# Two-layer deformable attention transformer with learned relative-position bias

A Trainium2 kernel in raw Bass, and a series of changes to it. Each change is traced through the code, then its result is given.

The kernel runs two layers over two images as four segments. Each segment has four head pairs, and the attention scores of each pair are built in two half-image phases. `plan()` gives every planned stage a step from -1 to `LAST_STEP`, and TensorE, ScalarE and VectorE each walk these steps with their own instruction stream, while the sync engine moves data and GPSIMD sets initial values. Matmul results go to PSUM, either into tile pairs that `ring()` hands out or into the two `scores` tiles. Explicit semaphores order everything: `pair_filled` and `pair_emptied` count the fills and releases of each pair, and named semaphores such as `logs_ready` or `max_widened` guard SBUF buffers. Inside one engine, `ordered` makes an instruction finish before the next is issued.

## The inputs

The reference program's inputs, by name, type and shape:

~~~text
x: float32 [2, 128, 32, 32]
L0_conv_bn1_g: float32 [128]
L0_conv_bn1_b: float32 [128]
L0_conv_bn2_g: float32 [128]
L0_conv_bn2_b: float32 [128]
L0_conv_qw: float32 [8, 16, 16]
L0_conv_kw: float32 [8, 16, 16]
L0_conv_vw: float32 [8, 16, 16]
L0_conv_out_w: float32 [128, 128]
L0_conv_out_b: float32 [128]
L0_conv_off_dw_w: float32 [16, 1, 6, 6]
L0_conv_off_dw_b: float32 [16]
L0_conv_off_pw_w: float32 [2, 16]
L0_conv_cpb_w1: float32 [2, 32]
L0_conv_cpb_b1: float32 [32]
L0_conv_cpb_w2: float32 [32, 32]
L0_conv_cpb_b2: float32 [32]
L0_conv_cpb_w3: float32 [32, 1]
L0_conv_cpb_b3: float32 [1]
L0_conv_mlp_w1: float32 [512, 128]
L0_conv_mlp_b1: float32 [512]
L0_conv_mlp_w2: float32 [128, 512]
L0_conv_mlp_b2: float32 [128]
L1_conv_bn1_g: float32 [128]
L1_conv_bn1_b: float32 [128]
L1_conv_bn2_g: float32 [128]
L1_conv_bn2_b: float32 [128]
L1_conv_qw: float32 [8, 16, 16]
L1_conv_kw: float32 [8, 16, 16]
L1_conv_vw: float32 [8, 16, 16]
L1_conv_out_w: float32 [128, 128]
L1_conv_out_b: float32 [128]
L1_conv_off_dw_w: float32 [16, 1, 6, 6]
L1_conv_off_dw_b: float32 [16]
L1_conv_off_pw_w: float32 [2, 16]
L1_conv_cpb_w1: float32 [2, 32]
L1_conv_cpb_b1: float32 [32]
L1_conv_cpb_w2: float32 [32, 32]
L1_conv_cpb_b2: float32 [32]
L1_conv_cpb_w3: float32 [32, 1]
L1_conv_cpb_b3: float32 [1]
L1_conv_mlp_w1: float32 [512, 128]
L1_conv_mlp_b1: float32 [512]
L1_conv_mlp_w2: float32 [128, 512]
L1_conv_mlp_b2: float32 [128]
~~~

## The kernel

This version passes the check below. Parts that the changes do not touch are left out, as marked.

~~~python
from contextlib import ExitStack
import numpy as np
import concourse.bass as bass
from concourse import mybir
F32 = mybir.dt.float32
F32R = mybir.dt.float32r
BF16 = mybir.dt.bfloat16
ALU = mybir.AluOpType
ACT = mybir.ActivationFunctionType
AX_X = mybir.AxisListType.X
LAYERS, B, C, H, W = 2, 2, 128, 32, 32
G, DH = 8, 16
HW = H * W
KS, DF = 6, 4
HD = WD = 8
NKV = HD * WD
HID = 32
FF = 4 * C
OFF_SCALE = 4.0
EPS = 1e-05
PAD = H + 2
SEGS = LAYERS * B
PAIRS = G // 2
UNITS = SEGS * PAIRS
ROWS = CT = 4
STRIDES = 8
PHASES = 2 * UNITS
UNIT_STEPS = 2 * STRIDES
SEG_STEPS = PAIRS * UNIT_STEPS
ALL_STEPS = SEGS * SEG_STEPS
HALF = HW // 2
CHUNKS = HW // 128
MLP_PARTS = FF // 128
UPS = MLP_PARTS // 2
H1_BUFS = 3
H2_BUFS = 2
RING = 3
PRODUCTS = ((0, 0), (0, 1), (0, 2), (1, 0), (1, 1), (2, 0))
FY_ROWS = len(PRODUCTS) * CT
BIAS_ROWS = (FY_ROWS, FY_ROWS + 1, FY_ROWS + 2)
VEC = ["bn1_g", "bn1_b", "bn2_g", "bn2_b", "out_b", "mlp_b2", "dw_b", "w1x", "w1y", "b1", "b3"]
# ... lines 42 to 47 left out
WCOLS = _at
MLP_AT = COLS["mlp_w1"][0]
EARLY = COLS["qw"][1]
CONST, _at = {}, 0
for _name, _n in [("ident", 128), ("gridq", W), ("gridkv", 2), ("neg_x", 1), ("neg_y", CHUNKS), ("ones", 32), ("own", 2),
                  ("part", 3), ("is_bias", 1), ("own_key", 128)]:
    CONST[_name] = (_at, _at + _n)
    _at += _n
CCOLS = _at
BEFORE_SLOTS = {
    ("dve", "norm1", 0): 28, ("pe", "q", 0): 28, ("act", "q_out", 0): 28, ("dve", "conv_products", 0): 31,
    ("dve", "conv_products", 1): 32,
    ("pe", "image_t", 0): 30, ("act", "image_t_out", 0): 30, ("dve", "conv_sum", 0): 33,
    ("dve", "conv_sum", 1): 34, ("act", "conv_gelu", 0): 33, ("pe", "offset", 0): 35,
    ("act", "offset_tanh", 0): 35, ("dve", "positions", 0): 38, ("pe", "spread", 0): 37,
    ("act", "features", 0): 37, ("act", "spread_out", 0): 37, ("dve", "features_sign", 0): 40,
    ("act", "distances", 0): 39, ("act", "distances", 1): 40, ("act", "distances", 2): 41,
    ("act", "distances", 3): 42, ("dve", "hats", 0): 43, ("dve", "hats", 1): 45,
    ("dve", "hat_products", 0): 46, ("dve", "hat_products", 1): 47, ("pe", "sample", 0): 48, ("dve", "sample_out", 0): 50,
    ("pe", "keys_values", 0): 51, ("act", "keys_values_out", 0): 51,
}
AFTER_SLOTS = {
    ("pe", "attend", 0): 5, ("act", "attend_out", 0): 5, ("dve", "reciprocal", 0): 9, ("dve", "divide", 0): 12,
    ("pe", "project", 0): 12, ("dve", "residual1", 0): 14, ("pe", "mlp_up", 0): 14, ("act", "mlp_gelu", 0): 14,
    ("pe", "mlp_up", 1): 15, ("act", "mlp_gelu", 1): 15, ("pe", "mlp_down", 0): 17, ("dve", "residual2", 0): 19,
}
SOFTMAX_SLOTS = {("pe", "scores_t"): 2, ("dve", "score_max"): 4, ("act", "widen_max"): 3,
                 ("pe", "max_off"): 4, ("act", "exp"): 4}
TERMS_SLOT = 12
PROLOGUE = {
    "pe": ["q", "image_t", "offset", "spread", "u_rows"],
    "act": ["q_out", "image_t_out", "conv_gelu", "offset_tanh", "features", "spread_out"] + ["distances"] * 4,
    "dve": ["norm1", "w1y_rows", "conv_products", "conv_products", "conv_sum", "conv_sum", "positions", "features_sign",
            "fy_weights", "hats", "hats", "hidden_terms"],
}
LATE_SLOTS = {("dve", "hat_products", 0): 2, ("dve", "hat_products", 1): 2,
              ("pe", "sample", 0): 3, ("dve", "sample_out", 0): 4, ("pe", "keys_values", 0): 5,
              ("act", "keys_values_out", 0): 5}
LAST = 2 * SEGS - 1
PART = HALF // 2
TAIL_SLOTS = {
    ("dve", "invert_last", 0): 8, ("pe", "project_last", 0): 8, ("dve", "invert_last", 1): 9, ("pe", "project_last", 1): 10,
    ("dve", "residual1_last", 0): 10, ("pe", "up_last", 0): 11, ("act", "gelu_last", 0): 11,
    ("dve", "residual1_last", 1): 12, ("pe", "up_last", 1): 12, ("act", "gelu_last", 1): 12,
    ("pe", "down_last", 0): 13, ("dve", "residual2_last", 0): 13, ("pe", "down_last", 1): 14,
    ("dve", "residual2_last", 1): 14,
}
QK_STRIDE = 6
def plan():
    at = {e: {} for e in ("pe", "act", "dve")}
    parts = {}
    for (engine, stage, part) in list(BEFORE_SLOTS) + list(AFTER_SLOTS):
        parts[engine, stage] = max(parts.get((engine, stage), 0), part + 1)
    def put(engine, step, stage, n):
        at[engine].setdefault(step, []).append((stage, n))
    for engine, stages in PROLOGUE.items():
        for k, stage in enumerate(stages):
            put(engine, -1, stage, stages[:k].count(stage))
    for (engine, stage, n), step in LATE_SLOTS.items():
        put(engine, step, stage, n)
    put("pe", 20, "u_rows", 1)
    put("dve", 21, "fy_weights", 1)
    for half in range(2 * SEGS):
        end = SEG_STEPS * (half // 2 + 1) - STRIDES * (1 - half % 2)
        for (engine, stage, part), step in AFTER_SLOTS.items():
            if half < LAST or stage == "attend":
                put(engine, end + step, stage, parts[engine, stage] * half + part)
    for (engine, stage, part), step in TAIL_SLOTS.items():
        put(engine, ALL_STEPS + step, stage, part)
    for phase in range(PHASES):
        for (engine, stage), step in SOFTMAX_SLOTS.items():
            put(engine, STRIDES * (phase + 1) + step, stage, phase)
    for unit in range(1, UNITS):
        put("dve", UNIT_STEPS * (unit - 1) + TERMS_SLOT, "hidden_terms", unit)
    for seg in range(1, SEGS):
        for (engine, stage, part), step in BEFORE_SLOTS.items():
            put(engine, SEG_STEPS * (seg - 1) + step, stage, parts[engine, stage] * seg + part)
    return at
PLAN = plan()
LAST_STEP = max(max(at) for at in PLAN.values())
RELEASES = {"up_last": MLP_PARTS, "spread": 2, "keys_values": 5, "attend": 2, "mlp_up": 2}
RING_STAGES = ("u_rows", "q", "image_t", "offset", "spread", "sample", "keys_values", "scores_t", "attend",
# ... lines 130 to 133 left out
    def fill(stage, n):
        pair = free.pop(0)
        before = emptied[pair]
        filled[pair] += 1
        emptied[pair] += RELEASES.get(stage, 1)
        place[stage, n] = (pair, filled[pair], before, emptied[pair])
        return pair
# ... lines 141 to 153 left out
PLACE = ring()
def build(nc, x_in, consts, weights, x_out, features_dram, fy_dram, reciprocals_dram):
    with ExitStack() as ctx:
        def sb(name, shape, dt=F32):
            return ctx.enter_context(nc.sbuf_tensor(name, shape, dt))
        def ps(name, n):
            return ctx.enter_context(nc.psum_tensor(name, [128, n], F32))
        def sem(name):
            return ctx.enter_context(nc.semaphore(name))
# ... lines 163 to 212 left out
        setup_done = sem("setup_done")
        borders_zeroed = sem("borders_zeroed")
        ones_set = sem("ones_set")
        ones_stored = sem("ones_stored")
        xn_ready = sem("xn_ready")
        conv_multiplied = [sem(f"conv_multiplied{k}") for k in range(2)]
        conv_ready = sem("conv_ready")
        gelu_ready = sem("gelu_ready")
        pos_ready = sem("pos_ready")
        logs_ready = sem("logs_ready")
        feat_ready = sem("feat_ready")
        feat_stored = sem("feat_stored")
        fy_ready = sem("fy_ready")
        fy_stored = sem("fy_stored")
        hats_ready = sem("hats_ready")
        hat_x_ready = sem("hat_x_ready")
        bilinear_ready = [sem(f"bilinear_ready{k}") for k in range(2)]
        distances_ready = sem("distances_ready")
        feat_loaded = [sem(f"feat_loaded{p}") for p in range(2)]
# ... lines 232 to 262 left out
        def w(l, name):
            a, b = COLS[name]
            return wts[l][:, a:b]
        def cst(name):
            a, b = CONST[name]
            return const[:, a:b]
        def bank(h):
            return slice(HALF * h, HALF * (h + 1))
        def last(part):
            return slice(HALF + PART * part, HALF + PART * (part + 1))
        def part_of(part):
            return slice(PART * part, PART * (part + 1))
        def pair_of(stage, n):
            return pairs[PLACE[stage, n][0]]
        def wait_filled(engine, stage, n):
            pair, filled, _, _ = PLACE[stage, n]
            engine.wait_ge(pair_filled[pair], filled)
        def wait_emptied(engine, stage, n):
            pair, _, _, emptied = PLACE[stage, n]
            engine.wait_ge(pair_emptied[pair], emptied)
        def conv_product(engine, seg, oy):
            q = qpad[seg % 2][:]
            taps = w(seg // B, "dw_w").rearrange("p (a k) -> p a k", a=1).broadcast_to([128, WD, KS * KS])\
                .rearrange("p o (a b) -> p o a b", a=KS)
            window = bass.AP(tensor=q.tensor, offset=q.offset + DF * oy * PAD,
                             ap=[q.ap[0], [DF, WD], [PAD, KS], [1, KS]])
            out = conv_prod[:, WD * oy:WD * (oy + 1)].rearrange("p o (a b) -> p o a b", a=KS)
            return engine.tensor_tensor(out, window, taps, ALU.mult)
        block = ctx.enter_context(nc.Block())
        @block.sync
        def _(sp):
# ... lines 294 to 307 left out
            def store_features(seg):
                sp.wait_ge(feat_ready, seg + 1)
                sp.dma_start(features_dram[seg].rearrange("c u k q -> k (c u) q"), feat[:]).then_inc(feat_stored, 16)
            def store_fy(seg, parts):
                for k, (part, _) in enumerate(PRODUCTS):
                    if part in parts:
                        sp.wait_ge(fy_ready, 3 * seg + part + 1)
                        sp.dma_start(fy_dram[seg, k], fy_part[part][:].rearrange("p u q -> p (u q)")).then_inc(fy_stored, 16)
            def load_features(unit):
                seg, pair, p = unit // PAIRS, unit % PAIRS, unit % 2
                sp.wait_ge(feat_stored, 16 * (seg + 1))
                if unit == 1:
                    sp.wait_ge(terms_ready, 2)
                if unit >= 2:
                    sp.wait_ge(h1_ready, UNIT_STEPS * (unit - 1))
# ... lines 323 to 340 left out
            def store_out(half):
                b, h = half // 2 % B, half % 2
                wait_emptied(sp, "mlp_down", half)
                sp.dma_start(x_out[b][:, bank(h)], x[b][:, bank(h)]).then_inc(out_stored, 16)
            sp.dma_start(x[0][:], x_in[0]).then_inc(x_loaded[0], 16)
# ... lines 346 to 368 left out
            store_out(2 * (SEGS - B) + 1)
            invert_sums(LAST - 1)
            store_out(LAST - 1)
            for part in range(2):
                sp.wait_ge(last_out_ready, part + 1)
                sp.dma_start(x_out[B - 1][:, last(part)], x[B - 1][:, last(part)]).then_inc(out_stored, 16)
            sp.wait_ge(out_stored, 16 * (2 * B + 1))
        @block.gpsimd
        def _(pool):
            for p in range(2):
                pool.memset(qpad[p][:], 0.0).then_inc(borders_zeroed, 1)
            pool.memset(fy[0][:], 1.0).then_inc(ones_set, 1)
        @block.scalar
        def _(act):
            def relu2(g, j):
                wait_filled(act, "z", 2 * g + j)
                if g >= H2_BUFS:
                    act.wait_ge(bias_added, g - H2_BUFS + 1 + j)
                emptied("z", 2 * g + j, act.activation(h2[j][g % H2_BUFS][:].rearrange("p r n -> p (r n)"),
                                                       pair_of("z", 2 * g + j)[:], ACT.Relu))
            def copy_scores(phase):
                unit, h = phase // 2, phase % 2
                seg = unit // PAIRS
                act.wait_ge(bias_added, STRIDES * (phase + 1) + 1)
                act.wait_ge(qk_added, phase + 1)
                if seg:
                    wait_filled(act, "attend", 2 * (seg - 1) + h)
                act.activation(probs[:, unit % PAIRS, bank(h)], scores[phase % 2][:], ACT.Identity, bias=w(seg // B, "b3"))\
                    .then_inc(scores_copied, 1)
            def ordered(ins):
                ordered.n += 1
                ins.then_inc(act_order, 1)
                act.wait_ge(act_order, ordered.n)
            ordered.n = 0
            def emptied(stage, n, ins):
                ins.then_inc(pair_emptied[PLACE[stage, n][0]], 1)
            def q_out(seg):
                if seg < 2:
                    act.wait_ge(borders_zeroed, 2)
                wait_filled(act, "q", seg)
                inner = qpad[seg % 2][:, 1:H + 1, 1:W + 1]
                emptied("q", seg, act.activation(inner, pair_of("q", seg)[:].rearrange("p (y x) -> p y x", y=H), ACT.Copy))
            def image_t_out(seg):
                wait_filled(act, "image_t", seg)
                emptied("image_t", seg, act.activation(image_t[:].rearrange("p k c -> p (k c)"), pair_of("image_t", seg)[:],
                                                       ACT.Copy))
            def conv_gelu(seg):
                act.wait_ge(conv_ready, 2 * (seg + 1))
                act.activation(conv_act[:], conv[:], ACT.Gelu, bias=w(seg // B, "dw_b")).then_inc(gelu_ready, 1)
            def offset_tanh(seg):
                wait_filled(act, "offset", seg)
                emptied("offset", seg, act.activation(tanh[:].rearrange("p c u -> p (c u)"),
                                                      pair_of("offset", seg)[:, 0:2 * PAIRS], ACT.Tanh))
            def features(seg):
                act.wait_ge(pos_ready, seg + 1)
                ordered(act.activation(pos_abs[:], pos[:], ACT.Abs))
                if seg:
                    act.wait_ge(feat_stored, 16 * seg)
                    act.wait_ge(fy_ready, 3 * seg)
                act.activation(pos_sign[:], pos[:], ACT.Sign).then_inc(logs_ready, 1)
                act.activation(pos_log[:], pos_abs[:], ACT.Ln, bias=1.0).then_inc(logs_ready, 1)
            def spread_out(seg):
                wait_filled(act, "spread", seg)
                here = pair_of("spread", seg)
                emptied("spread", seg, act.activation(hat_x[:], here[:, bank(0)], ACT.Abs, bias=cst("neg_x")))
                emptied("spread", seg, act.activation(key_y, here[:, bank(1)], ACT.Copy))
            def distances(n):
                wait_emptied(act, "spread", n // 4)
                for k in (2 * (n % 4), 2 * (n % 4) + 1):
                    act.activation(hat_y[:, k], key_y, ACT.Abs, bias=cst("neg_y")[:, k:k + 1]).then_inc(distances_ready, 1)
            def attend_out(half):
                wait_filled(act, "attend", half)
                here, h = pair_of("attend", half), half % 2
                emptied("attend", half, act.activation(att_den[:, bank(h)], here[:, bank(0)], ACT.Copy))
                emptied("attend", half, act.activation(att_sum[:, bank(h)], here[:, bank(1)], ACT.Copy))
            def keys_values_out(seg):
                wait_filled(act, "keys_values", seg)
                here = pair_of("keys_values", seg)
                for u in range(PAIRS):
                    rows = slice(32 * u, 32 * (u + 1))
                    emptied("keys_values", seg, act.activation(keys_t[seg % 2][rows, u], here[rows, 0:128], ACT.Copy,
                                                               scale=DH ** -0.5))
                emptied("keys_values", seg, act.activation(values[seg % 2][:], here[:, HALF:HALF + C], ACT.Copy))
            def widen_max(phase):
                wait_emptied(act, "scores_t", phase)
                if phase:
                    act.wait_ge(max_taken_off, phase)
                act.activation(neg_max_wide[:], neg_max[phase % 2][:].unsqueeze(2).broadcast_to([128, CHUNKS, NKV]), ACT.Copy)\
                    .then_inc(max_widened, 1)
            def exp(phase):
                unit, h = phase // 2, phase % 2
                act.wait_ge(max_taken_off, phase + 1)
                act.activation(probs[:, unit % PAIRS, bank(h)], scores[phase % 2][:], ACT.Exp, bias=w(unit // PAIRS // B, "b3"))\
                    .then_inc(exp_ready, 1)
            def mlp_gelu(n):
                half, part = n // UPS, n % UPS
                wait_filled(act, "mlp_up", n)
                for k in range(2):
                    c = 2 * part + k
                    emptied("mlp_up", n, act.activation(mlp_h[:, c, bank(half % 2)], pair_of("mlp_up", n)[:, bank(k)], ACT.Gelu,
                                                        bias=w(half // 2 // B, "mlp_b1")[:, c:c + 1]))
            def gelu_last(part):
                for c in range(MLP_PARTS):
                    act.wait_ge(last_up, MLP_PARTS * part + c // 2 * 2 + 2)
                    emptied("up_last", part, act.activation(mlp_h[:, c, last(part)], pair_of("up_last", part)[:, PART * c:PART * (c + 1)],
                                                            ACT.Gelu, bias=w(LAYERS - 1, "mlp_b1")[:, c:c + 1]))
            stages = {"q_out": q_out, "gelu_last": gelu_last, "image_t_out": image_t_out, "conv_gelu": conv_gelu,
                      "offset_tanh": offset_tanh, "features": features, "spread_out": spread_out,
                      "distances": distances, "attend_out": attend_out,
                      "keys_values_out": keys_values_out, "exp": exp, "widen_max": widen_max,
                      "mlp_gelu": mlp_gelu}
            act.wait_ge(setup_done, 1)
            ordered(act.activation(conv_act[:, 0:1], keys_t[0][:, 0, 0:1], ACT.Gelu))
            act.wait_ge(const_loaded, 16)
            act.wait_ge(early_loaded[0], 16)
            for name, n in PLAN["act"][-1]:
                stages[name](n)
            for g in range(LAST_STEP + 1):
                if g == SEG_STEPS // 2:
# ... lines 488 to 497 left out
        def _(dve):
            def ordered(ins):
                ordered.n += 1
                ins.then_inc(dve_order, 1)
                dve.wait_ge(dve_order, ordered.n)
            ordered.n = 0
            def emptied(stage, n, ins):
                ins.then_inc(pair_emptied[PLACE[stage, n][0]], 1)
            def first_layer(g):
# ... lines 507 to 509 left out
                if g % UNIT_STEPS == 0:
                    dve.wait_ge(terms_ready, 2 * (unit + 1))
                ys = slice(H // 2 * h, H // 2 * (h + 1))
                dve.tensor_tensor(h1[g % H1_BUFS][:].rearrange("p c (y x) -> p c y x", x=W),
# ... lines 514 to 516 left out
            def norm1(seg):
# ... lines 518 to 520 left out
                else:
                    for h in range(2):
                        wait_emptied(dve, "mlp_down", 2 * (seg - B) + h)
                if seg:
                    dve.wait_ge(distances_ready, CHUNKS * seg)
                dve.tensor_scalar(xn[:], x[b][:], scale[:, l, 0:1], w(l, "bn1_b"), ALU.mult, ALU.add)\
                    .then_inc(xn_ready, 1)
            def conv_products(n):
                seg, part = n // 2, n % 2
                wait_emptied(dve, "q", seg)
                for oy in range(HD // 2 * part, HD // 2 * (part + 1)):
                    conv_product(dve, seg, oy).then_inc(conv_multiplied[part], 1)
            def conv_sum(n):
                seg, part = n // 2, n % 2
                dve.wait_ge(conv_multiplied[part], HD // 2 * (seg + 1))
                if seg >= 1:
                    dve.wait_ge(gelu_ready, seg)
                s = slice(NKV // 2 * part, NKV // 2 * (part + 1))
                dve.tensor_reduce(conv[:, s], conv_prod[:, s], AX_X, ALU.add).then_inc(conv_ready, 1)
            def positions(seg):
                wait_emptied(dve, "offset", seg)
                if seg >= 1:
                    wait_filled(dve, "spread", seg - 1)
                    dve.wait_ge(logs_ready, 2 * seg)
                for xy in range(2):
                    ordered(dve.tensor_scalar(coord[:, 0, PAIRS * xy:PAIRS * (xy + 1)], tanh[:, xy], OFF_SCALE,
                                              cst("gridkv")[:, xy:xy + 1], ALU.mult, ALU.add))
                ordered(dve.tensor_scalar(coord[:, 1], coord[:, 0], 2.0, 1.0 / (HD - 1), ALU.mult, ALU.mult))
                ordered(dve.tensor_scalar(coord[:, 2], coord[:, 1], -1.0, None, ALU.add))
                ordered(dve.tensor_scalar(coord[:, 1], coord[:, 2], 1.0, W / 2.0, ALU.add, ALU.mult))
                ordered(dve.tensor_scalar(coord[:, 3], coord[:, 1], -0.5, None, ALU.add))
                dve.tensor_tensor(pos[:], cst("gridq").unsqueeze(1).broadcast_to([128, 2 * PAIRS, W]),
                                  coord[:, 2].unsqueeze(2).broadcast_to([128, 2 * PAIRS, W]), ALU.subtract)\
                    .then_inc(pos_ready, 1)
            def features_sign(seg):
                dve.wait_ge(logs_ready, 2 * (seg + 1))
                dve.tensor_tensor(feat[:], pos_sign[:], pos_log[:], ALU.mult).then_inc(feat_ready, 1)
                dve.wait_ge(feat_ready, seg + 1)
                if seg:
                    dve.wait_ge(fy_stored, 16 * len(PRODUCTS) * seg)
                y = feat[:, PAIRS:2 * PAIRS]
                dve.tensor_copy(fy_part[0][:], y).then_inc(fy_ready, 1)
                dve.wait_ge(fy_ready, 3 * seg + 1)
                ordered(dve.tensor_tensor(fy_rest[:], y, fy_part[0][:], ALU.subtract))
                dve.tensor_copy(fy_part[1][:], fy_rest[:]).then_inc(fy_ready, 1)
                dve.wait_ge(fy_ready, 3 * seg + 2)
                dve.tensor_tensor(fy_part[2][:], fy_rest[:], fy_part[1][:], ALU.subtract).then_inc(fy_ready, 1)
            def w1y_rows(l):
                dve.wait_ge(late_loaded[l], 16)
                if l:
                    wait_filled(dve, "u_rows", l - 1)
                dve.tensor_scalar(w1y_of_key[:], cst("own_key"), w(l, "w1y"), None, ALU.mult).then_inc(w1y_ready, 1)
            def fy_weights(l):
                wait_filled(dve, "u_rows", l)
                ins = dve.scalar_tensor_tensor(out=u_full[:], in0=w(l, "b2_row"), scalar=cst("is_bias"),
# ... lines 576 to 585 left out
                dve.scalar_tensor_tensor(out=u_rows[l][:], in0=u_part[2][:], scalar=cst("part")[:, 2:3], in1=u_rest[:],
                                         op0=ALU.mult, op1=ALU.add).then_inc(u_ready, 1)
                if l == 0:
                    w1y_rows(1)
            def hats(n):
                dve.wait_ge(distances_ready, CHUNKS // 2 * (n + 1))
                if n % 2 == 0:
                    dve.tensor_scalar(hat_x[:], hat_x[:], 1.0, 1.0, ALU.min, ALU.subtract).then_inc(hat_x_ready, 1)
                    dve.wait_ge(hat_x_ready, n // 2 + 1)
                y = hat_y[:, 4 * (n % 2):4 * (n % 2) + 4]
                dve.tensor_scalar(y, y, 1.0, 1.0, ALU.min, ALU.subtract).then_inc(hats_ready, 1)
            def hat_products(n):
                seg, part = n // 2, n % 2
                dve.wait_ge(hats_ready, 2 * seg + 1 + part)
                for k in range(CHUNKS // 2 * part, CHUNKS // 2 * (part + 1)):
                    dve.tensor_tensor(bilinear[:, k], hat_y[:, k], hat_x[:], ALU.mult).then_inc(bilinear_ready[part], 1)
            def sample_out(seg):
                wait_filled(dve, "sample", seg)
                if seg >= 1:
                    wait_filled(dve, "keys_values", seg - 1)
                emptied("sample", seg, dve.tensor_tensor(
                    sampled[:], pair_of("sample", seg)[:, 0:128].rearrange("p (h k) -> p h k", h=2),
                    cst("own").unsqueeze(2).broadcast_to([128, 2, NKV]), ALU.mult))
            def hidden_terms(unit):
                l, p = unit // PAIRS // B, unit % 2
                dve.wait_ge(feat_loaded[p], 16 * ROWS * (unit // 2 + 1))
                dve.tensor_scalar(hx[p], hx[p], w(l, "w1x"), w(l, "b1"), ALU.mult, ALU.add).then_inc(terms_ready, 1)
                dve.tensor_scalar(hy[p], hy[p], w(l, "w1y"), -1.0, ALU.mult, ALU.mult).then_inc(terms_ready, 1)
            def score_max(phase):
                wait_filled(dve, "scores_t", phase)
                if phase >= 2:
                    dve.wait_ge(max_widened, phase - 1)
                emptied("scores_t", phase, dve.tensor_reduce(
                    neg_max[phase % 2][:], pair_of("scores_t", phase)[:, 0:HALF].rearrange("p (n j) -> p n j", j=NKV), AX_X,
                    ALU.max, negate=True))
            def reciprocal(half):
                dve.wait_ge(sums_packed, 16 * (half + 1))
                dve.reciprocal(packed_sums[:], packed_sums[:]).then_inc(reciprocal_ready, 1)
            def divide(half):
                here = bank(half % 2)
                dve.wait_ge(reciprocals_spread, 16 * (half + 1))
                wait_emptied(dve, "attend", half)
                if half // 2 + 1 < SEGS:
                    dve.wait_ge(distances_ready, CHUNKS * (half // 2 + 2))
                dve.tensor_tensor(attended[:, here], att_sum[:, here], att_den[:, here], ALU.mult).then_inc(attended_ready, 1)
            def residual1(half):
                l, b, here = half // 2 // B, half // 2 % B, bank(half % 2)
                wait_filled(dve, "project", half)
                emptied("project", half, dve.scalar_tensor_tensor(
                    out=x[b][:, here], in0=pair_of("project", half)[:, 0:HALF], scalar=w(l, "out_b"), in1=x[b][:, here],
                    op0=ALU.add, op1=ALU.add))
                wait_emptied(dve, "project", half)
                dve.tensor_scalar(xn2[:, here], x[b][:, here], scale[:, l, 1:2], w(l, "bn2_b"), ALU.mult, ALU.add)\
                    .then_inc(xn2_ready, 1)
            def residual2(half):
                l, b, here = half // 2 // B, half // 2 % B, bank(half % 2)
                wait_filled(dve, "mlp_down", half)
                emptied("mlp_down", half, dve.scalar_tensor_tensor(
                    out=x[b][:, here], in0=pair_of("mlp_down", half)[:, 0:HALF], scalar=w(l, "mlp_b2"), in1=x[b][:, here],
                    op0=ALU.add, op1=ALU.add))
            def invert_last(part):
                here = pair_of("attend", LAST)
                dve.wait_ge(last_sums_ready, 1)
                dve.reciprocal(att_den[:, last(part)], here[:, part_of(part)]).then_inc(last_inverted, 1)
                dve.wait_ge(last_inverted, part + 1)
                wait_filled(dve, "attend", LAST)
                emptied("attend", LAST, dve.tensor_tensor(attended[:, last(part)], here[:, last(part)], att_den[:, last(part)],
                                                          ALU.mult))
            def residual1_last(part):
                dve.wait_ge(last_projected, part + 1)
                here = x[B - 1][:, last(part)]
                ordered(dve.scalar_tensor_tensor(out=here, in0=scores[part][:, 0:PART], scalar=w(LAYERS - 1, "out_b"),
                                                 in1=here, op0=ALU.add, op1=ALU.add))
                dve.tensor_scalar(xn2[:, last(part)], here, scale[:, LAYERS - 1, 1:2], w(LAYERS - 1, "bn2_b"), ALU.mult, ALU.add)\
                    .then_inc(last_xn2_ready, 1)
            def residual2_last(part):
                dve.wait_ge(last_down, part + 1)
                here = x[B - 1][:, last(part)]
                dve.scalar_tensor_tensor(out=here, in0=scores[part][:, 0:PART], scalar=w(LAYERS - 1, "mlp_b2"),
                                         in1=here, op0=ALU.add, op1=ALU.add).then_inc(last_out_ready, 1)
            def set_up(l):
                dve.wait_ge(early_loaded[l], 16)
                for k, name in ((0, "bn1_g"), (1, "bn2_g")):
                    ordered(dve.tensor_scalar(scale[:, l, k:k + 1], w(l, name), float(1.0 / np.sqrt(1.0 + EPS)), None,
                                              ALU.mult))
# ... lines 671 to 690 left out
        def _(pe):
            def key_rows(r):
                return slice(32 * r, 32 * (r + 1))
            def z_of(g, r):
                return pair_of("z", 2 * g + r // 2)[:, bank(r % 2)]
            def correction(g, r, **flags):
                unit, h, t = g // UNIT_STEPS, g // STRIDES % 2, g % STRIDES
                y = fy[unit // PAIRS % 2][key_rows(r), t, unit % PAIRS, H // 2 * h:H // 2 * (h + 1)]
                return pe.matmul(z_of(g, r), u_rows[unit // PAIRS // B][key_rows(r)],
                                 y.unsqueeze(2).broadcast_to([32, H // 2, W]), **flags)
# ... lines 701 to 737 left out
            def queries_keys(phase):
                unit, h = phase // 2, phase % 2
                seg, u = unit // PAIRS, unit % PAIRS
                wait_emptied(pe, "keys_values", seg)
                for c in range(CT):
                    k = slice(32 * c, 32 * (c + 1))
# ... lines 744 to 747 left out
            def turn(stage, n):
                pair, _, before, _ = PLACE[stage, n]
                if before:
                    pe.wait_ge(pair_emptied[pair], before)
            def filled(stage, n, ins):
                ins.then_inc(pair_filled[PLACE[stage, n][0]], 1)
            def u_of_layer(l):
                pe.wait_ge(late_loaded[l], 16)
                pe.wait_ge(w1y_ready, l + 1)
                turn("u_rows", l)
                filled("u_rows", l, pe.matmul(pair_of("u_rows", l)[:, 0:128], w1y_of_key[:], w(l, "w2"), start=True, stop=True))
            def q(seg):
                pe.wait_ge(xn_ready, seg + 1)
                turn("q", seg)
                for h in range(2):
                    ins = pe.matmul(pair_of("q", seg)[:, bank(h)], w(seg // B, "qw"), xn[:, bank(h)], start=True, stop=True)
                filled("q", seg, ins)
            def image_transpose(seg):
                turn("image_t", seg)
                for k in range(CHUNKS):
                    s = slice(128 * k, 128 * (k + 1))
                    ins = pe.transpose(pair_of("image_t", seg)[:, s], xn[:, s], cst("ident"))
                filled("image_t", seg, ins)
            def offset(seg):
                pe.wait_ge(gelu_ready, seg + 1)
                turn("offset", seg)
                pw = w(seg // B, "pw").rearrange("p (h n) -> p h n", h=2)
                for h in range(2):
                    ins = pe.matmul(pair_of("offset", seg)[NKV * h:NKV * (h + 1), 0:2 * PAIRS], conv_act[:], pw[:, h],
                                    start=True, stop=True)
                filled("offset", seg, ins)
            def spread(seg):
                pe.wait_ge(pos_ready, seg + 1)
                turn("spread", seg)
                for n in range(2 * PAIRS):
                    ins = pe.matmul(pair_of("spread", seg)[:, 128 * n:128 * (n + 1)],
                                    coord[:, 3, n:n + 1].broadcast_to([128, 128]), cst("ident"), start=True, stop=True)
                filled("spread", seg, ins)
            def sample(seg):
                wait_emptied(pe, "image_t", seg)
                for k in range(2):
                    pe.wait_ge(bilinear_ready[k], 4 * (seg + 1))
# ... lines 790 to 795 left out
                filled("sample", seg, ins)
            def keys_values(seg):
                wait_emptied(pe, "sample", seg)
                turn("keys_values", seg)
                s = sampled[:].rearrange("p h k -> p (h k)")
                here = pair_of("keys_values", seg)
                pe.matmul(here[:, 0:128], w(seg // B, "kw"), s, start=True, stop=True)
                filled("keys_values", seg, pe.matmul(here[:, HALF:HALF + C], s, w(seg // B, "vw"), start=True, stop=True))
            def scores_transpose(phase):
                unit, h = phase // 2, phase % 2
                pe.wait_ge(scores_copied, phase + 1)
                turn("scores_t", phase)
                for k in range(CHUNKS // 2):
                    s = slice(128 * k, 128 * (k + 1))
                    ins = pe.transpose(pair_of("scores_t", phase)[:, s], probs[:, unit % PAIRS, bank(h)][:, s], cst("ident"))
                filled("scores_t", phase, ins)
            def max_off(phase):
                pe.wait_ge(max_widened, phase + 1)
                for k in range(CHUNKS // 2):
                    ins = pe.matmul(scores[phase % 2][:, 128 * k:128 * (k + 1)],
                                    neg_max_wide[:, 2 * k:2 * (k + 1)].rearrange("p n j -> p (n j)"),
                                    ident_r[:], start=False, stop=True, skip_group_check=True)
                ins.then_inc(max_taken_off, 1)
            def attend(half):
                seg, h = half // 2, half % 2
                pe.wait_ge(exp_ready, 2 * PAIRS * (seg + 1) - 1 + h)
# ... lines 822 to 828 left out
                filled("attend", half, ins)
            def project(half):
                pe.wait_ge(attended_ready, half + 1)
                turn("project", half)
                filled("project", half, pe.matmul(pair_of("project", half)[:, 0:HALF], w(half // 2 // B, "out_w"),
                                                  attended[:, bank(half % 2)], start=True, stop=True))
            def mlp_up(n):
                half, part = n // UPS, n % UPS
                pe.wait_ge(xn2_ready, half + 1)
                turn("mlp_up", n)
                for k in range(2):
                    c = 2 * part + k
                    ins = pe.matmul(pair_of("mlp_up", n)[:, bank(k)], w(half // 2 // B, "mlp_w1")[:, 128 * c:128 * (c + 1)],
                                    xn2[:, bank(half % 2)], start=True, stop=True)
                filled("mlp_up", n, ins)
            def mlp_down(half):
                turn("mlp_down", half)
                for part in range(UPS):
                    wait_emptied(pe, "mlp_up", UPS * half + part)
                for c in range(MLP_PARTS):
                    ins = pe.matmul(pair_of("mlp_down", half)[:, 0:HALF], w(half // 2 // B, "mlp_w2")[:, 128 * c:128 * (c + 1)],
                                    mlp_h[:, c, bank(half % 2)], start=c == 0, stop=c == MLP_PARTS - 1)
                filled("mlp_down", half, ins)
            def project_last(part):
                pair, _, _, emptied = PLACE["attend", LAST]
                pe.wait_ge(pair_emptied[pair], emptied - 1 + part)
                pe.wait_ge(exp_ready, PHASES - 1 + part)
                pe.matmul(scores[part][:, 0:PART], w(LAYERS - 1, "out_w"), attended[:, last(part)], start=True, stop=True,
                          skip_group_check=True).then_inc(last_projected, 1)
            def up_last(part):
                pe.wait_ge(last_xn2_ready, part + 1)
                turn("up_last", part)
                for c in range(MLP_PARTS):
                    pe.matmul(pair_of("up_last", part)[:, PART * c:PART * (c + 1)], w(LAYERS - 1, "mlp_w1")[:, 128 * c:128 * (c + 1)],
                              xn2[:, last(part)], start=True, stop=True, skip_group_check=True).then_inc(last_up, 1)
            def down_last(part):
                pair, _, _, emptied = PLACE["up_last", part]
                for c in range(MLP_PARTS):
                    pe.wait_ge(pair_emptied[pair], emptied - MLP_PARTS + 1 + c)
                    ins = pe.matmul(scores[part][:, 0:PART], w(LAYERS - 1, "mlp_w2")[:, 128 * c:128 * (c + 1)],
                                    mlp_h[:, c, last(part)], start=c == 0, stop=c == MLP_PARTS - 1, skip_group_check=True)
                ins.then_inc(last_down, 1)
            stages = {"project_last": project_last, "up_last": up_last, "down_last": down_last, "u_rows": u_of_layer, "q": q, "image_t": image_transpose, "offset": offset, "spread": spread,
                      "sample": sample, "keys_values": keys_values, "scores_t": scores_transpose, "max_off": max_off,
                      "attend": attend, "project": project, "mlp_up": mlp_up, "mlp_down": mlp_down}
            pe.wait_ge(const_loaded, 16)
            pe.wait_ge(early_loaded[0], 16)
            for name, n in PLAN["pe"][-1]:
                stages[name](n)
            pe.wait_ge(setup_done, 1)
            for g in range(LAST_STEP + 1):
                if g == SEG_STEPS // 2:
                    pe.wait_ge(early_loaded[1], 16)
                    pe.wait_ge(late_loaded[1], 16)
                if g <= ALL_STEPS:
                    corrections(g)
                if g < ALL_STEPS:
                    layer2(g)
                for name, n in PLAN["pe"].get(g, []):
# ... lines 888 to 892 left out
def lay_out_weights(get):
    out = np.zeros((128, WCOLS), np.float32)
    def put(name, a):
        lo, hi = COLS[name]
        out[:, lo:hi] = np.reshape(a, (128, hi - lo))
    for name in ("bn1_g", "bn1_b", "bn2_g", "bn2_b", "out_b", "mlp_b2"):
        put(name, get(name))
    put("dw_b", np.tile(get("off_dw_b"), G))
    put("w1x", np.tile(get("cpb_w1")[0], ROWS))
    put("w1y", np.tile(get("cpb_w1")[1], ROWS))
    put("b1", np.tile(get("cpb_b1"), ROWS))
    put("b2_row", np.broadcast_to(np.tile(get("cpb_b2"), CT), (128, 128)))
    put("b3", np.tile(get("cpb_b3"), 128))
    put("mlp_b1", get("mlp_b1").reshape(MLP_PARTS, 128).T)
    put("dw_w", np.tile(get("off_dw_w").reshape(DH, KS * KS), (G, 1)))
# ... lines 908 to 932 left out
    def put(name, a):
        lo, hi = CONST[name]
        out[:, lo:hi] = a
# ... lines 936 to 953 left out
def kernel(**inputs):
# ... lines 955 to 962 left out
    args = [nc.dram_tensor(n, a.shape, F32, kind="ExternalInput").ap() for n, a in arrays.items()]
    out = nc.dram_tensor("out_dram", (B, C, HW), F32, kind="ExternalOutput").ap()
    features = nc.dram_tensor("features_dram", (SEGS, 2, PAIRS, 2 * NKV, W), F32, kind="Internal").ap()
    fy_rows = nc.dram_tensor("fy_dram", (SEGS, 8, 128, PAIRS * H), BF16, kind="Internal").ap()
    reciprocals = nc.dram_tensor("reciprocals_dram", (2 * SEGS, G, HALF), F32, kind="Internal").ap()
# ... lines 968 to 971 left out
~~~

## The check

Each version is built for the chip and then run in the instruction-level simulator with its race detector on. The run must end, and the outputs must be finite and agree with the reference within bounds. A version can fail by a data race (a PSUM bank conflict among them), a semaphore race, a deadlock, NaN or inf, wrong values, a read of memory that it has not written, or a refusal by the build. The simulator fills memory that was never written with NaN and refuses most reads of bytes that still belong to an earlier tile.

## Change 1, to the kernel above

This one passes the check and is taken as given; a later change starts from it.

~~~diff
--- before.py
+++ after.py
@@ -219,6 +219,8 @@
         conv_ready = sem("conv_ready")
         gelu_ready = sem("gelu_ready")
         pos_ready = sem("pos_ready")
+        coord_ready = sem("coord_ready")
+        first_abs_ready = sem("first_abs_ready")
         logs_ready = sem("logs_ready")
         feat_ready = sem("feat_ready")
         feat_stored = sem("feat_stored")
@@ -375,6 +377,13 @@
             sp.wait_ge(out_stored, 16 * (2 * B + 1))
         @block.gpsimd
         def _(pool):
+            def widen_max(phase):
+                wait_emptied(pool, "scores_t", phase)
+                if phase:
+                    pool.wait_ge(max_taken_off, phase)
+                pool.tensor_copy(neg_max_wide[:], neg_max[phase % 2][:].unsqueeze(2).broadcast_to([128, CHUNKS, NKV]))\
+                    .then_inc(max_widened, 1)
+            stages = {"widen_max": widen_max}
             for p in range(2):
                 pool.memset(qpad[p][:], 0.0).then_inc(borders_zeroed, 1)
             pool.memset(fy[0][:], 1.0).then_inc(ones_set, 1)
~~~

## Change 2, on top of change 1

~~~diff
--- before.py
+++ after.py
@@ -71,7 +71,7 @@
     ("pe", "project", 0): 12, ("dve", "residual1", 0): 14, ("pe", "mlp_up", 0): 14, ("act", "mlp_gelu", 0): 14,
     ("pe", "mlp_up", 1): 15, ("act", "mlp_gelu", 1): 15, ("pe", "mlp_down", 0): 17, ("dve", "residual2", 0): 19,
 }
-SOFTMAX_SLOTS = {("pe", "scores_t"): 2, ("dve", "score_max"): 4, ("act", "widen_max"): 3,
+SOFTMAX_SLOTS = {("pe", "scores_t"): 2, ("dve", "score_max"): 4, ("pool", "widen_max"): 3,
                  ("pe", "max_off"): 4, ("act", "exp"): 4}
 TERMS_SLOT = 12
 PROLOGUE = {
@@ -94,7 +94,7 @@
 }
 QK_STRIDE = 6
 def plan():
-    at = {e: {} for e in ("pe", "act", "dve")}
+    at = {e: {} for e in ("pe", "act", "dve", "pool")}
     parts = {}
     for (engine, stage, part) in list(BEFORE_SLOTS) + list(AFTER_SLOTS):
         parts[engine, stage] = max(parts.get((engine, stage), 0), part + 1)
@@ -219,8 +219,6 @@
         conv_ready = sem("conv_ready")
         gelu_ready = sem("gelu_ready")
         pos_ready = sem("pos_ready")
-        coord_ready = sem("coord_ready")
-        first_abs_ready = sem("first_abs_ready")
         logs_ready = sem("logs_ready")
         feat_ready = sem("feat_ready")
         feat_stored = sem("feat_stored")
@@ -387,6 +385,9 @@
             for p in range(2):
                 pool.memset(qpad[p][:], 0.0).then_inc(borders_zeroed, 1)
             pool.memset(fy[0][:], 1.0).then_inc(ones_set, 1)
+            for g in range(LAST_STEP + 1):
+                for name, n in PLAN["pool"].get(g, []):
+                    stages[name](n)
         @block.scalar
         def _(act):
             def relu2(g, j):
@@ -484,7 +485,7 @@
             stages = {"q_out": q_out, "gelu_last": gelu_last, "image_t_out": image_t_out, "conv_gelu": conv_gelu,
                       "offset_tanh": offset_tanh, "features": features, "spread_out": spread_out,
                       "distances": distances, "attend_out": attend_out,
-                      "keys_values_out": keys_values_out, "exp": exp, "widen_max": widen_max,
+                      "keys_values_out": keys_values_out, "exp": exp,
                       "mlp_gelu": mlp_gelu}
             act.wait_ge(setup_done, 1)
             ordered(act.activation(conv_act[:, 0:1], keys_t[0][:, 0, 0:1], ACT.Gelu))
~~~

The change plans `widen_max` on a new "pool" engine, runs it in the GPSIMD block, takes it out of ScalarE's stages and drops two semaphores. Two things are to be checked: whether `neg_max` and `neg_max_wide` are each protected by a semaphore on both sides of the GPSIMD copy, and whether every planned stage is found in the `stages` table of its engine.

`score_max(p)` on VectorE writes `neg_max[p % 2]` and raises the pair's `pair_emptied`; the GPSIMD copy reads it after `wait_emptied(pool, "scores_t", phase)`. From phase 2 on, `score_max(p)` waits for p - 1 increments of `max_widened`. These are copies 0 to p - 2, the last being the previous reader of that buffer. `neg_max_wide` is a single buffer. Copy p waits for `max_taken_off` at p, raised by the fourth matmul of `max_off(p - 1)`. The TensorE page of the Trainium skill says matmuls complete in program order, so all four reads are over. `max_off(p)` waits for p + 1 in `max_widened`, so it reads a finished copy.

`plan()` gives "pool" only `widen_max`, at steps 8(p + 1) + 3 for 32 phases: 11 to 259, inside a loop that ends at `LAST_STEP`, 270. GPSIMD's `stages` holds that name, and ScalarE's twelve planned stages are all in its own table.

Ahead of the copies GPSIMD has only three memsets without waits, and each copy carries the waits it had on ScalarE, so no circle of waits arises.

Verdict: it passes the check.

Result: the version passed the check.

## Change 3, on top of change 2

~~~diff
--- before.py
+++ after.py
@@ -219,6 +219,8 @@
         conv_ready = sem("conv_ready")
         gelu_ready = sem("gelu_ready")
         pos_ready = sem("pos_ready")
+        coord_ready = sem("coord_ready")
+        first_abs_ready = sem("first_abs_ready")
         logs_ready = sem("logs_ready")
         feat_ready = sem("feat_ready")
         feat_stored = sem("feat_stored")
@@ -430,12 +432,15 @@
                 emptied("offset", seg, act.activation(tanh[:].rearrange("p c u -> p (c u)"),
                                                       pair_of("offset", seg)[:, 0:2 * PAIRS], ACT.Tanh))
             def features(seg):
-                act.wait_ge(pos_ready, seg + 1)
-                ordered(act.activation(pos_abs[:], pos[:], ACT.Abs))
                 if seg:
+                    act.wait_ge(pos_ready, seg + 1)
+                    ordered(act.activation(pos_abs[:], pos[:], ACT.Abs))
                     act.wait_ge(feat_stored, 16 * seg)
                     act.wait_ge(fy_ready, 3 * seg)
-                act.activation(pos_sign[:], pos[:], ACT.Sign).then_inc(logs_ready, 1)
+                    act.activation(pos_sign[:], pos[:], ACT.Sign).then_inc(logs_ready, 1)
+                else:
+                    ordered(act.activation(conv_act[:, 0:1], cst("ones")[:, 0:1], ACT.Ln, bias=1.0))
+                    act.wait_ge(first_abs_ready, 1)
                 act.activation(pos_log[:], pos_abs[:], ACT.Ln, bias=1.0).then_inc(logs_ready, 1)
             def spread_out(seg):
                 wait_filled(act, "spread", seg)
@@ -459,12 +464,6 @@
                     emptied("keys_values", seg, act.activation(keys_t[seg % 2][rows, u], here[rows, 0:128], ACT.Copy,
                                                                scale=DH ** -0.5))
                 emptied("keys_values", seg, act.activation(values[seg % 2][:], here[:, HALF:HALF + C], ACT.Copy))
-            def widen_max(phase):
-                wait_emptied(act, "scores_t", phase)
-                if phase:
-                    act.wait_ge(max_taken_off, phase)
-                act.activation(neg_max_wide[:], neg_max[phase % 2][:].unsqueeze(2).broadcast_to([128, CHUNKS, NKV]), ACT.Copy)\
-                    .then_inc(max_widened, 1)
             def exp(phase):
                 unit, h = phase // 2, phase % 2
                 act.wait_ge(max_taken_off, phase + 1)
@@ -562,9 +561,20 @@
                 dve.tensor_tensor(pos[:], cst("gridq").unsqueeze(1).broadcast_to([128, 2 * PAIRS, W]),
                                   coord[:, 2].unsqueeze(2).broadcast_to([128, 2 * PAIRS, W]), ALU.subtract)\
                     .then_inc(pos_ready, 1)
+                if seg == 0:
+                    dve.wait_ge(pos_ready, 1)
+                    dve.scalar_tensor_tensor(out=pos_abs[:], in0=pos[:], scalar=-1.0, in1=pos[:], op0=ALU.mult, op1=ALU.max)\
+                        .then_inc(first_abs_ready, 1)
+                    dve.tensor_scalar(pos_sign[:], pos[:], 0.0, 2.0, ALU.is_ge, ALU.mult).then_inc(logs_ready, 1)
+                ordered(dve.tensor_scalar(coord[:, 1], coord[:, 2], 1.0, W / 2.0, ALU.add, ALU.mult))
+                dve.tensor_scalar(coord[:, 3], coord[:, 1], -0.5, None, ALU.add).then_inc(coord_ready, 1)
             def features_sign(seg):
                 dve.wait_ge(logs_ready, 2 * (seg + 1))
-                dve.tensor_tensor(feat[:], pos_sign[:], pos_log[:], ALU.mult).then_inc(feat_ready, 1)
+                if seg:
+                    dve.tensor_tensor(feat[:], pos_sign[:], pos_log[:], ALU.mult).then_inc(feat_ready, 1)
+                else:
+                    dve.scalar_tensor_tensor(out=feat[:], in0=pos_sign[:], scalar=-1.0, in1=pos_log[:], op0=ALU.add, op1=ALU.mult)\
+                        .then_inc(feat_ready, 1)
                 dve.wait_ge(feat_ready, seg + 1)
                 if seg:
                     dve.wait_ge(fy_stored, 16 * len(PRODUCTS) * seg)
@@ -787,7 +797,7 @@
                                     start=True, stop=True)
                 filled("offset", seg, ins)
             def spread(seg):
-                pe.wait_ge(pos_ready, seg + 1)
+                pe.wait_ge(coord_ready, seg + 1)
                 turn("spread", seg)
                 for n in range(2 * PAIRS):
                     ins = pe.matmul(pair_of("spread", seg)[:, 128 * n:128 * (n + 1)],
~~~

The change moves the first segment's `pos_abs` and `pos_sign` to VectorE, adds writes of `coord[:, 1]` and `coord[:, 3]` after `pos`, and deletes ScalarE's `widen_max`. Two things are to be checked: whether both writes of `coord[:, 3]` are ordered and leave the value `spread` needs, and whether `logs_ready` reaches each awaited count only after `pos_sign` and `pos_log` are written.

`positions` writes `coord[:, 1]` and then `coord[:, 3]` inside `ordered`, which waits for each to complete. After `pos` it writes both again from the unchanged `coord[:, 2]` with the same formulas; the last write raises `coord_ready`, once per call. `spread(seg)` waits for `seg + 1`, so it reads after its segment's second write. From segment 1 on, `wait_filled(dve, "spread", seg - 1)` holds the next first write until the earlier matmuls have finished. Both writes leave the same value, and no read falls between them.

In segment 0 VectorE raises `logs_ready` after `pos_sign`, and ScalarE raises it after `pos_log`, having waited on `first_abs_ready`. Segment 1's raises need `pos_ready` at 2, hence `positions(1)`, which waits for `logs_ready` at 2. A count of 2 therefore means both tiles of segment 0. Later segments raise it twice on ScalarE behind the same gate.

`pos_sign` is 0 or 2, so `feat` is plus or minus `pos_log`, and zero where `pos` is zero. ScalarE's `stages` does not list `widen_max`, so deleting it removes no call. The `Ln` write to `conv_act[:, 0:1]` comes after `offset_tanh(0)` on ScalarE, which waits for the matmuls of `offset(0)` that read `conv_act`.

Verdict: it passes the check.

Result: the version passed the check.

## Change 4, on top of change 2

~~~diff
--- before.py
+++ after.py
@@ -219,6 +219,8 @@
         conv_ready = sem("conv_ready")
         gelu_ready = sem("gelu_ready")
         pos_ready = sem("pos_ready")
+        coord_ready = sem("coord_ready")
+        first_abs_ready = sem("first_abs_ready")
         logs_ready = sem("logs_ready")
         feat_ready = sem("feat_ready")
         feat_stored = sem("feat_stored")
@@ -430,12 +432,15 @@
                 emptied("offset", seg, act.activation(tanh[:].rearrange("p c u -> p (c u)"),
                                                       pair_of("offset", seg)[:, 0:2 * PAIRS], ACT.Tanh))
             def features(seg):
-                act.wait_ge(pos_ready, seg + 1)
-                ordered(act.activation(pos_abs[:], pos[:], ACT.Abs))
                 if seg:
+                    act.wait_ge(pos_ready, seg + 1)
+                    ordered(act.activation(pos_abs[:], pos[:], ACT.Abs))
                     act.wait_ge(feat_stored, 16 * seg)
                     act.wait_ge(fy_ready, 3 * seg)
-                act.activation(pos_sign[:], pos[:], ACT.Sign).then_inc(logs_ready, 1)
+                    act.activation(pos_sign[:], pos[:], ACT.Sign).then_inc(logs_ready, 1)
+                else:
+                    ordered(act.activation(conv_act[:, 0:1], cst("ones")[:, 0:1], ACT.Ln, bias=1.0))
+                    act.wait_ge(first_abs_ready, 1)
                 act.activation(pos_log[:], pos_abs[:], ACT.Ln, bias=1.0).then_inc(logs_ready, 1)
             def spread_out(seg):
                 wait_filled(act, "spread", seg)
@@ -557,14 +562,23 @@
                                               cst("gridkv")[:, xy:xy + 1], ALU.mult, ALU.add))
                 ordered(dve.tensor_scalar(coord[:, 1], coord[:, 0], 2.0, 1.0 / (HD - 1), ALU.mult, ALU.mult))
                 ordered(dve.tensor_scalar(coord[:, 2], coord[:, 1], -1.0, None, ALU.add))
-                ordered(dve.tensor_scalar(coord[:, 1], coord[:, 2], 1.0, W / 2.0, ALU.add, ALU.mult))
-                ordered(dve.tensor_scalar(coord[:, 3], coord[:, 1], -0.5, None, ALU.add))
                 dve.tensor_tensor(pos[:], cst("gridq").unsqueeze(1).broadcast_to([128, 2 * PAIRS, W]),
                                   coord[:, 2].unsqueeze(2).broadcast_to([128, 2 * PAIRS, W]), ALU.subtract)\
                     .then_inc(pos_ready, 1)
+                if seg == 0:
+                    dve.wait_ge(pos_ready, 1)
+                    dve.scalar_tensor_tensor(out=pos_abs[:], in0=pos[:], scalar=-1.0, in1=pos[:], op0=ALU.mult, op1=ALU.max)\
+                        .then_inc(first_abs_ready, 1)
+                    dve.tensor_scalar(pos_sign[:], pos[:], 0.0, 2.0, ALU.is_ge, ALU.mult).then_inc(logs_ready, 1)
+                ordered(dve.tensor_scalar(coord[:, 1], coord[:, 2], 1.0, W / 2.0, ALU.add, ALU.mult))
+                dve.tensor_scalar(coord[:, 3], coord[:, 1], -0.5, None, ALU.add).then_inc(coord_ready, 1)
             def features_sign(seg):
                 dve.wait_ge(logs_ready, 2 * (seg + 1))
-                dve.tensor_tensor(feat[:], pos_sign[:], pos_log[:], ALU.mult).then_inc(feat_ready, 1)
+                if seg:
+                    dve.tensor_tensor(feat[:], pos_sign[:], pos_log[:], ALU.mult).then_inc(feat_ready, 1)
+                else:
+                    dve.scalar_tensor_tensor(out=feat[:], in0=pos_sign[:], scalar=-1.0, in1=pos_log[:], op0=ALU.add, op1=ALU.mult)\
+                        .then_inc(feat_ready, 1)
                 dve.wait_ge(feat_ready, seg + 1)
                 if seg:
                     dve.wait_ge(fy_stored, 16 * len(PRODUCTS) * seg)
@@ -787,7 +801,7 @@
                                     start=True, stop=True)
                 filled("offset", seg, ins)
             def spread(seg):
-                pe.wait_ge(pos_ready, seg + 1)
+                pe.wait_ge(coord_ready, seg + 1)
                 turn("spread", seg)
                 for n in range(2 * PAIRS):
                     ins = pe.matmul(pair_of("spread", seg)[:, 128 * n:128 * (n + 1)],
~~~

The change computes the first segment's `pos_abs` and `pos_sign` on VectorE, moves the last two `coord` writes after `pos`, and makes `spread` wait on `coord_ready`. Two things are to be checked: whether `logs_ready`, raised by two engines, reaches each awaited count only after `pos_sign` and `pos_log` are written, and whether the `Ln` write to `conv_act[:, 0:1]` follows every read by `offset`.

In segment 0, VectorE waits for `pos_ready`, writes `pos_abs` and raises `first_abs_ready`, then writes `pos_sign` and raises `logs_ready`. ScalarE waits for `first_abs_ready`, writes `pos_log` and raises `logs_ready` again. `features_sign(0)` waits for 2. `features(1)` cannot supply either raise: it needs `pos_ready` at 2, and `positions(1)` first waits for `logs_ready` at 2. Each later segment adds two raises from ScalarE behind the same wait, `2 * seg`, so every awaited count covers both tiles.

`offset(0)` reads `conv_act[:]` in two matmuls, and `filled` sits on the second. TensorE completes matmuls in program order, as its page in the Trainium skill states. ScalarE's prologue runs `offset_tanh` before `features`, and `offset_tanh(0)` starts with `wait_filled(act, "offset", 0)`, so the `Ln` write follows both reads. `conv_gelu(1)` then rewrites all of `conv_act` before raising `gelu_ready` to the 2 that `offset(1)` awaits.

The `coord[:, 1]` write is `ordered`, `coord[:, 3]` raises `coord_ready` once per call, and `spread(seg)` waits for `seg + 1`.

Verdict: it passes the check.

Result: the version passed the check.
